# Attention phase of a fused LM-layer kernel: scratch output of the row-maximum pass, and the waits ahead of the per-head loads

A Trainium2 kernel in raw Bass, reviewed for correctness before it was run.

## The reference

~~~python
import numpy as np
import jax
import jax.numpy as jnp
def _softmax(x, axis=-1):
    return jax.nn.softmax(x, axis=axis)
def _gelu(x):
    return jax.nn.gelu(x, approximate=True)
def _silu(x):
    return jax.nn.silu(x)
def _sigmoid(x):
    return jax.nn.sigmoid(x)
def _layernorm(x, axis=-1, eps=1e-05):
    m = jnp.mean(x, axis=axis, keepdims=True)
    v = jnp.var(x, axis=axis, keepdims=True)
    return (x - m) / jnp.sqrt(v + eps)
def _scatter_add(tgt, idx, src, axis=0):
    return tgt.at[idx].add(src)
def _segment_sum(src, seg, n):
    return jax.ops.segment_sum(src, seg, n)
kernel_name = 'mk_lm_tower_d1_tok_ids4096_r4_ce0cf0'
def setup_inputs(seed: int=0):
    np.random.seed(seed)
    _w = jnp.asarray
    def _rec_inputs():
        import jax
        import jax.numpy as jnp
        _rk = jax.random.key(seed)
        x = jax.random.randint(jax.random.fold_in(_rk, 1), (1, 2048), 0, 31993, jnp.int32)
        mask_BS_i1_0 = jnp.where(jnp.ones((1, 2048), dtype=bool), 1, 0).astype(jnp.int32)
        mask_BS_i0_1 = jnp.where(jnp.ones((1, 2048), dtype=bool), 0, 1).astype(jnp.int32)
        return (x, mask_BS_i1_0, mask_BS_i0_1)
    x, mask_BS_i1_0, mask_BS_i0_1 = _rec_inputs()
    def _L0_tok_setup():
        import jax, jax.numpy as jnp
        import numpy as np
        V, D, R = (8000, 1024, 128)
        B, S = (2, 1024)
        SCALE = 2.0
        PAD = 0
        key = jax.random.key(seed)
        ks = jax.random.split(key, 12)
        inp = {'x': jax.random.randint(ks[0], (B, S), 0, V, dtype=jnp.int32), 'cl_mask': jax.random.randint(ks[1], (B, S), 0, 2, dtype=jnp.int32), 'lm_mask': jax.random.randint(ks[2], (B, S), 0, 2, dtype=jnp.int32), 'cl_prime_mask': jax.random.randint(ks[3], (B, S), 0, 2, dtype=jnp.int32), 'weight': jax.random.normal(ks[4], (V, D), dtype=jnp.float32) * 0.02, 'lora_A_cl': jax.random.normal(ks[5], (V, R), dtype=jnp.float32) * 0.02, 'lora_B_cl': jax.random.normal(ks[6], (R, D), dtype=jnp.float32), 'lora_A_lm': jax.random.normal(ks[7], (V, R), dtype=jnp.float32) * 0.02, 'lora_B_lm': jax.random.normal(ks[8], (R, D), dtype=jnp.float32), 'lora_A_cl_prime': jax.random.normal(ks[9], (V, R), dtype=jnp.float32) * 0.02, 'lora_B_cl_prime': jax.random.normal(ks[10], (R, D), dtype=jnp.float32)}
        return inp
    _L0_tok_all = _L0_tok_setup()
    _L0_tok_in = {k: v for k, v in _L0_tok_all.items() if k in ('weight', 'lora_A_cl', 'lora_B_cl', 'lora_A_lm', 'lora_B_lm', 'lora_A_cl_prime', 'lora_B_cl_prime')}
    del _L0_tok_all
    def _L0_attn_setup():
        import jax, jax.numpy as jnp
        import numpy as np
        import math
        HIDDEN = 1024
        NUM_HEADS = 32
        HEAD_DIM = HIDDEN // NUM_HEADS
        SCALE = 1.0 / HEAD_DIM
        def _alibi_slopes(n_heads: int) -> np.ndarray:
            cp2 = 2 ** math.floor(math.log2(n_heads))
            base = 2 ** (-2 ** (-(math.log2(cp2) - 3)))
            slopes = base ** np.arange(1, cp2 + 1, dtype=np.float32)
            if cp2 != n_heads:
                extra_base = 2 ** (-2 ** (-(math.log2(2 * cp2) - 3)))
                n_rem = min(cp2, n_heads - cp2)
                extra = extra_base ** np.arange(1, 1 + 2 * n_rem, 2, dtype=np.float32)
                slopes = np.concatenate([slopes, extra])
            return slopes.astype(np.float32)
        key = jax.random.key(seed)
        k1, k2, k3, k4, k5 = jax.random.split(key, 5)
        B, S = (2, 512)
        return {'hidden_states': jax.random.normal(k1, (B, S, HIDDEN), dtype=jnp.float32), 'w_attn': jax.random.normal(k2, (HIDDEN, 3 * HIDDEN), dtype=jnp.float32) * 0.02, 'b_attn': jnp.zeros((3 * HIDDEN,), dtype=jnp.float32), 'w_proj': jax.random.normal(k3, (HIDDEN, HIDDEN), dtype=jnp.float32) * 0.02, 'b_proj': jnp.zeros((HIDDEN,), dtype=jnp.float32)}
    _L0_attn_all = _L0_attn_setup()
    _L0_attn_in = {k: v for k, v in _L0_attn_all.items() if k in ('w_attn', 'b_attn', 'w_proj', 'b_proj')}
    del _L0_attn_all
    def _L0_ffn_setup():
        import jax, jax.numpy as jnp
        import numpy as np
        SCALING = 32.0 / 16.0
        key = jax.random.key(seed)
        ks = jax.random.split(key, 7)
        B, T, D, O, R, E = (4, 512, 1024, 1024, 16, 8)
        x = jax.random.normal(ks[0], (B, T, D), dtype=jnp.float32)
        base_W = jax.random.normal(ks[1], (O, D), dtype=jnp.float32) * D ** (-0.5)
        base_b = jax.random.normal(ks[2], (O,), dtype=jnp.float32) * 0.01
        router_W = jax.random.normal(ks[3], (2 * E - 1, D), dtype=jnp.float32) * D ** (-0.5)
        router_b = jax.random.normal(ks[4], (2 * E - 1,), dtype=jnp.float32) * 0.01
        A = jax.random.normal(ks[5], (E, R, D), dtype=jnp.float32) * D ** (-0.5)
        Bm = jax.random.normal(ks[6], (E, O, R), dtype=jnp.float32) * R ** (-0.5)
        assigned_idx = 0
        others = [i for i in range(E) if i != assigned_idx]
        expert_map = jnp.array([assigned_idx] * E + others, dtype=jnp.int32)
        return {'x': x, 'base_W': base_W, 'base_b': base_b, 'router_W': router_W, 'router_b': router_b, 'A': A, 'B': Bm, 'expert_map': expert_map}
    _L0_ffn_all = _L0_ffn_setup()
    _L0_ffn_in = {k: v for k, v in _L0_ffn_all.items() if k in ('base_W', 'base_b', 'router_W', 'router_b', 'A', 'B', 'expert_map')}
    del _L0_ffn_all
    return {'x': x, 'mask_BS_i1_0': mask_BS_i1_0, 'mask_BS_i0_1': mask_BS_i0_1, 'L0_tok_weight': _L0_tok_in['weight'], 'L0_tok_lora_A_cl': _L0_tok_in['lora_A_cl'], 'L0_tok_lora_B_cl': _L0_tok_in['lora_B_cl'], 'L0_tok_lora_A_lm': _L0_tok_in['lora_A_lm'], 'L0_tok_lora_B_lm': _L0_tok_in['lora_B_lm'], 'L0_tok_lora_A_cl_prime': _L0_tok_in['lora_A_cl_prime'], 'L0_tok_lora_B_cl_prime': _L0_tok_in['lora_B_cl_prime'], 'L0_attn_w_attn': _L0_attn_in['w_attn'], 'L0_attn_b_attn': _L0_attn_in['b_attn'], 'L0_attn_w_proj': _L0_attn_in['w_proj'], 'L0_attn_b_proj': _L0_attn_in['b_proj'], 'L0_ffn_base_W': _L0_ffn_in['base_W'], 'L0_ffn_base_b': _L0_ffn_in['base_b'], 'L0_ffn_router_W': _L0_ffn_in['router_W'], 'L0_ffn_router_b': _L0_ffn_in['router_b'], 'L0_ffn_A': _L0_ffn_in['A'], 'L0_ffn_B': _L0_ffn_in['B'], 'L0_ffn_expert_map': _L0_ffn_in['expert_map']}
def reference(x, mask_BS_i1_0, mask_BS_i0_1, L0_tok_weight, L0_tok_lora_A_cl, L0_tok_lora_B_cl, L0_tok_lora_A_lm, L0_tok_lora_B_lm, L0_tok_lora_A_cl_prime, L0_tok_lora_B_cl_prime, L0_attn_w_attn, L0_attn_b_attn, L0_attn_w_proj, L0_attn_b_proj, L0_ffn_base_W, L0_ffn_base_b, L0_ffn_router_W, L0_ffn_router_b, L0_ffn_A, L0_ffn_B, L0_ffn_expert_map):
    import jax
    import jax.numpy as jnp
    def _L0_tok_ref(x, cl_mask, lm_mask, cl_prime_mask, weight, lora_A_cl, lora_B_cl, lora_A_lm, lora_B_lm, lora_A_cl_prime, lora_B_cl_prime):
        import jax, jax.numpy as jnp
        import numpy as np
        V, D, R = (8000, 1024, 128)
        B, S = (2, 1024)
        SCALE = 2.0
        PAD = 0
        result = weight[x]
        for A, Bm, m in ((lora_A_cl, lora_B_cl, cl_mask), (lora_A_lm, lora_B_lm, lm_mask), (lora_A_cl_prime, lora_B_cl_prime, cl_prime_mask)):
            after_A = A[x * m]
            result = result + SCALE * jnp.einsum('bsr,rd->bsd', after_A, Bm)
        return result
    def _L0_attn_ref(hidden_states, w_attn, b_attn, w_proj, b_proj):
        import jax, jax.numpy as jnp
        import numpy as np
        import math
        HIDDEN = 1024
        NUM_HEADS = 32
        HEAD_DIM = HIDDEN // NUM_HEADS
        SCALE = 1.0 / HEAD_DIM
        def _alibi_slopes(n_heads: int) -> np.ndarray:
            cp2 = 2 ** math.floor(math.log2(n_heads))
            base = 2 ** (-2 ** (-(math.log2(cp2) - 3)))
            slopes = base ** np.arange(1, cp2 + 1, dtype=np.float32)
            if cp2 != n_heads:
                extra_base = 2 ** (-2 ** (-(math.log2(2 * cp2) - 3)))
                n_rem = min(cp2, n_heads - cp2)
                extra = extra_base ** np.arange(1, 1 + 2 * n_rem, 2, dtype=np.float32)
                slopes = np.concatenate([slopes, extra])
            return slopes.astype(np.float32)
        B, S, _ = hidden_states.shape
        H, D = (NUM_HEADS, HEAD_DIM)
        qkv = hidden_states @ w_attn + b_attn
        q, k, v = jnp.split(qkv, 3, axis=-1)
        q = q.reshape(B, S, H, D)
        k = k.reshape(B, S, H, D)
        v = v.reshape(B, S, H, D)
        scores = jnp.einsum('bqhd,bkhd->bhqk', q, k) * SCALE
        slopes = jnp.asarray(_alibi_slopes(H))
        pos = jnp.arange(S)
        rel = pos[None, :] - pos[:, None]
        bias = slopes[:, None, None] * rel[None, :, :]
        causal = rel <= 0
        scores = jnp.where(causal[None, None], scores + bias[None], -jnp.inf)
        attn = jax.nn.softmax(scores, axis=-1)
        out = jnp.einsum('bhqk,bkhd->bqhd', attn, v).reshape(B, S, HIDDEN)
        return out @ w_proj + b_proj
    def _L0_ffn_ref(x, base_W, base_b, router_W, router_b, A, B, expert_map):
        import jax, jax.numpy as jnp
        import numpy as np
        SCALING = 32.0 / 16.0
        E = A.shape[0]
        base_out = jnp.einsum('btd,od->bto', x, base_W) + base_b
        logits = jnp.einsum('btd,nd->btn', x, router_W) + router_b
        probs = jax.nn.softmax(logits, axis=-1)
        topk_p, topk_i = jax.lax.top_k(probs, E)
        mapped = expert_map[topk_i]
        onehot = (mapped[..., None] == jnp.arange(E)).astype(x.dtype)
        w = jnp.einsum('btk,btke->bte', topk_p, onehot)
        h = jnp.einsum('btd,erd->bter', x, A)
        lora = jnp.einsum('bter,eor->bto', h * w[..., None], B) * SCALING
        return base_out + lora
    h = _L0_tok_ref(x, mask_BS_i1_0, mask_BS_i0_1, mask_BS_i0_1, L0_tok_weight, L0_tok_lora_A_cl, L0_tok_lora_B_cl, L0_tok_lora_A_lm, L0_tok_lora_B_lm, L0_tok_lora_A_cl_prime, L0_tok_lora_B_cl_prime)
    h = h + _L0_attn_ref(_layernorm(h, axis=-1), L0_attn_w_attn, L0_attn_b_attn, L0_attn_w_proj, L0_attn_b_proj)
    h = h + _L0_ffn_ref(_layernorm(h, axis=-1), L0_ffn_base_W, L0_ffn_base_b, L0_ffn_router_W, L0_ffn_router_b, L0_ffn_A, L0_ffn_B, L0_ffn_expert_map)
    return h
_drawn_inputs = setup_inputs
def setup_inputs(seed=0):
    import zlib
    import numpy as np
    out = dict(_drawn_inputs(seed))
    spreads = {'L0_attn_b_attn': (0.0, 0.1), 'L0_attn_b_proj': (0.0, 0.1)}
    factors = {'L0_ffn_base_b': 8.0, 'L0_ffn_router_b': 8.0}
    for name, (base, spread) in spreads.items():
        noise = np.random.default_rng([zlib.crc32(name.encode()), seed]).standard_normal(out[name].shape)
        drawn = base * np.exp(spread * noise) if base else spread * noise
        out[name] = jnp.asarray(drawn.astype(out[name].dtype))
    for name, factor in factors.items():
        out[name] = (out[name] * factor).astype(out[name].dtype)
    return out
~~~

## The kernel before

This version failed with a data race:

~~~text
RaceCondition: Single-core race (core 0)
WRITE(unread) without proper synchronization with prior op WRITE(unread) which is DVE instruction #389, but this WRITE is only synchronized with DVE instructions through #387.
Prior Instruction I-4821 : DVE TENSOR_TENSOR_REDUCE_ADD_MAX wait:S[item_done]>=1 out=[dt.float32@unread_set:[[1024, 128], [1, 1024]], dt.float32@top_set+6:[[32, 128], [1, 1]]] in=[dt.float32@p_s0_set:[[1024, 128], [1, 1024]], dt.float32@bias_set:[[2048, 128], [1, 1024]], -1000000000000000000000000000000000000, 1] isa_opcode=174 verify=True op_name=TENSOR_TENSOR_REDUCE_ADD_MAX rd1_en=True subdim=0 shape=CustomDveShape.TTSS imm2=0.0 row=1 perf_max=0 stateful=False 
Current Instruction I-4823 : DVE TENSOR_TENSOR_REDUCE_ADD_MAX wait:S[item_done]>=2 out=[dt.float32@unread_set:[[1024, 128], [1, 1024]], dt.float32@top_set+7:[[32, 128], [1, 1]]] in=[dt.float32@p_s1_set:[[1024, 128], [1, 1024]], dt.float32@bias_set+1024:[[2048, 128], [1, 1024]], -1000000000000000000000000000000000000, 1] isa_opcode=174 verify=True op_name=TENSOR_TENSOR_REDUCE_ADD_MAX rd1_en=True subdim=0 shape=CustomDveShape.TTSS imm2=0.0 row=1 perf_max=0 stateful=False 
~~~

Parts that the change does not touch are left out, as marked.

~~~python
from contextlib import ExitStack
import numpy as np
import concourse.bass as bass
from concourse import mybir
F32 = mybir.dt.float32
F32R = mybir.dt.float32r
I32 = mybir.dt.int32
ALU = mybir.AluOpType
ACT = mybir.ActivationFunctionType
AX_X = mybir.AxisListType.X
P = 128
T = 2048
NT = T // P
D = 1024
KT = D // P
HALF = 512
V = 8000
R = 128
LORA = 3
TOK_SCALE = 2.0
EPS = 1e-5
H = 32
HD = D // H
QG = 4
NG = NT // QG
ATT_SCALE = 1.0 / HD
CHUNK = 1024
MASKED = -1.0e36
E = 8
ER = 128
NR = 2 * E - 1
ZW = ER + NR + 1
FFN_SCALE = 2.0
# ... lines 34 to 39 left out
def after(eng, sem, value):
    if isinstance(value, int) and value <= 0:
        return
    eng.wait_ge(sem, value)
def after_plainly(eng, passed, sem, value):
    after(eng, sem, value)
    if not isinstance(value, int):
        eng.sem_inc(passed, 1)
class Chain:
    def __init__(self, eng, sem, passed=None):
        self.eng, self.sem, self.passed, self.base, self.n, self.per = eng, sem, passed, 0, 0, None
    def begin(self, i):
        if self.per is None and not (isinstance(i, int) and i == 0):
# ... lines 53 to 59 left out
    def link(self, ins, plainly=False):
        self.n += 1
        ins.then_inc(self.sem, 1)
        if plainly:
            after_plainly(self.eng, self.passed, self.sem, self.base + self.n)
        else:
            self.eng.wait_ge(self.sem, self.base + self.n)
# ... lines 67 to 72 left out
def phase_embed(nc, a, xh, xl, ident, ident_made):
    with ExitStack() as ctx:
        sb = lambda n, s, d=F32: ctx.enter_context(nc.sbuf_tensor(n, s, d))
        ps = lambda n, s: ctx.enter_context(nc.psum_tensor(n, s, F32))
        sem = lambda n: ctx.enter_context(nc.semaphore(n))
# ... lines 78 to 131 left out
        def _(pool):
            passed = nc.alloc_semaphore("passed1")
# ... lines 134 to 138 left out
            def tile(i):
                for b in range(2):
                    t = 2 * i + b
                    after_plainly(pool, passed, gathered[b], 48 * i)
                    pool.tensor_copy(row_now[b][:], rows[:, bass.ds(t, 1), :].rearrange("p a k -> p (a k)")).then_inc(row_copied, 1)
                    after(pool, at_done, t - 1)
                    after(pool, xn_ready, t - 1)
                    after(pool, h_stored[b], 16 * i)
                    after_plainly(pool, passed, row_copied, t + 1)
                    for k, (table, dst) in enumerate(((a["tok_w"], w_row[b][:]), (a["tok_a1"], a_row[b][:, 0:R]),
                                                      (a["tok_a2"], a_row[b][:, R:LORA * R]))):
# ... lines 150 to 153 left out
        def _(dve):
            passed = nc.alloc_semaphore("passed2")
# ... lines 156 to 165 left out
            dve.tensor_tensor(lb_l[:], lb_raw[:], wide(lb_h[:]), ALU.subtract).then_inc(lb_split, 1)
            ln = Chain(dve, ln_step, passed)
            def split_xt(t, b, col):
                after(dve, xt_high, t + 1)
# ... lines 170 to 257 left out
def phase_qkv(nc, a, xh, xl, ident):
    with ExitStack() as ctx:
        sb = lambda n, s, d=F32: ctx.enter_context(nc.sbuf_tensor(n, s, d))
        ps = lambda n, s: ctx.enter_context(nc.psum_tensor(n, s, F32))
        sem = lambda n: ctx.enter_context(nc.semaphore(n))
        NB = T // HALF
        TB = HALF // P
        w_raw = [sb(f"wq_raw{b}", [P, KT, P]) for b in range(3)]
        w_h = [sb(f"wq_h{b}", [P, KT, P], F32R) for b in range(3)]
        w_l = [sb(f"wq_l{b}", [P, KT, P], F32R) for b in range(3)]
        bias = sb("qkv_bias", [P, 3, KT])
        y = [sb(f"y{k}", [P, HALF]) for k in range(2)]
        y_h = [sb(f"y_h{k}", [P, HALF], F32R) for k in range(NB)]
# ... lines 271 to 298 left out
        def _(sp):
            sp.dma_start(bias[:], a["b_qkv"]).then_inc(bias_in, 16)
            def load(i, b):
                after(sp, w_split, 3 * (i - 1) + b + 1)
# ... lines 303 to 324 left out
                after(act, y_done, NB * (3 * (i - 1) + b + 1))
                act.activation(w_h[b][:], w_raw[b][:], ACT.Copy).then_inc(w_high, 1)
            def results(i, b):
                for k in range(NB):
                    if b < 2:
                        act.wait_ge(y_biased, NB * (3 * i + b) + k + 1)
                        after(act, qk_stored[k], 32 * (2 * i + b))
                        act.activation(y_h[k][:], y[k % 2][:], ACT.Copy).then_inc(y_high, 1)
                    else:
                        act.wait_ge(vt_done, NB * i + k + 1)
                        after(act, v_stored[k % 2], 16 * (2 * i + k // 2))
                        act.activation(v_out[k % 2][:].rearrange("p a t d -> p t a d"), p_vt[k % 2][:].rearrange(
                            "p t (a d) -> p t a d", a=P // HD), ACT.Copy).then_inc(v_ready, 1)
            staggered(act, KT, weights, results)
        @block.vector
        def _(dve):
            dve.wait_ge(bias_in, 16)
            def weights(i, b):
                dve.wait_ge(w_high, 3 * i + b + 1)
                dve.tensor_tensor(w_l[b][:], w_raw[b][:], wide(w_h[b][:]), ALU.subtract).then_inc(w_split, 1)
            def results(i, b):
                for k in range(NB):
                    at = NB * (3 * i + b) + k
                    dve.wait_ge(y_done, at + 1)
                    if b == 2 and k >= 2:
                        dve.wait_ge(vt_done, NB * i + k - 1)
                    elif b == 0 and k < 2:
                        after(dve, vt_done, NB * (i - 1) + k + 3)
                    else:
                        dve.wait_ge(y_split, 2 * NB * i + NB * b + k - 1)
                    dve.tensor_scalar(y[k % 2][:], p_y[k][:], bias[:, b, bass.ds(i, 1)], ATT_SCALE if b == 0 else 1.0,
                                      ALU.add, ALU.mult).then_inc(y_biased, 1)
                    if b < 2:
                        dve.wait_ge(y_high, 2 * NB * i + NB * b + k + 1)
                        dve.tensor_tensor(y_l[k][:], y[k % 2][:], wide(y_h[k][:]), ALU.subtract).then_inc(y_split, 1)
            staggered(dve, KT, weights, results)
        @block.tensor
        def _(pe):
            def turn_v(i, k):
                pe.wait_ge(y_biased, NB * (3 * i + 2) + k + 1)
                after(pe, v_ready, NB * i + k - 1)
                for t in range(TB):
                    last = pe.transpose(p_vt[k % 2][:, t, :], y[k % 2][:, t * P:(t + 1) * P], ident[:])
                last.then_inc(vt_done, 1)
            def cols(i):
                for b in range(3):
                    g = 3 * i + b
                    pe.wait_ge(w_split, g + 1)
                    for k in range(NB):
                        after(pe, y_biased, NB * (g - 1) + k + 1)
                        n = slice(k * HALF, (k + 1) * HALF)
                        for c in range(KT):
                            last = product3(pe, p_y[k][:], w_h[b][:, c, :], w_l[b][:, c, :], xh[:, c, n], xl[:, c, n],
                                            c == 0, c == KT - 1)
                        last.then_inc(y_done, 1)
                        if b == 0 and not (isinstance(i, int) and i == 0):
                            turn_v(i - 1, k)
            repeat(pe, KT, cols, 2)
            for k in range(NB):
                turn_v(KT - 1, k)
class HeadPlan:
    LAG = 4
    RING = 5
    def __init__(self):
        self.groups = list(range(NG - 1, -1, -1))
        self.slots = [(u, g, k) for u, g in enumerate(self.groups) for k in range(QG * g + QG)]
        n = len(self.slots)
        self.ends = [max(i for i, x in enumerate(self.slots) if x[0] == u) for u in range(NG)]
        ahead = []
        for u, g in enumerate(self.groups):
            own = [("score", u, q, c) for q in range(QG - 1, -1, -1) for c in range(0, P * (QG * g + q + 1), CHUNK)]
            if u:
                own.insert(2, ("shift", u - 1))
            ahead += own
        ahead.append(("shift", NG - 1))
        cost = [min(CHUNK, self.width(x) - x[3]) // P if x[0] == "score" else 1 for x in ahead]
        self.ahead = ahead
        timed = [(sum(cost[:i]) * (n - 2) / sum(cost), x) for i, x in enumerate(ahead)]
        for u in range(NG):
            at = self.ends[u] + self.LAG + 2
            timed.append((at % n + 0.5, ("output", u, at // n)))
        self.items = [(int(t), x) for t, x in sorted(timed, key=lambda y: y[0])]
        self.high = ["A" if i % 2 else "D" for i in range(n)]
        self.low = ["D" if i % 8 == 3 else "P" for i in range(n)]
    def width(self, x):
        return P * (QG * self.groups[x[1]] + x[2] + 1)
    def present(self, h):
        first, last = isinstance(h, int) and h == 0, isinstance(h, int) and h == H - 1
        return [(t, x) for t, x in self.items
                if not (first and x[0] == "output" and x[2]) and not (last and x[0] != "output")]
    def period(self, h):
        if isinstance(h, int) and h == -1:
            return [(0, x, i) for i, x in enumerate(self.ahead)]
        late = sum(1 for _, x in self.items if x[0] == "output" and x[2])
        base = len(self.ahead) + (len(self.items) * h - late if not isinstance(h, int) or h else 0)
        return [(t, x, base + i) for i, (t, x) in enumerate(self.present(h))]
    def buffer(self, h, i):
        late = sum(1 for _, x in self.items if x[0] == "output" and x[2])
        if isinstance(h, int) and h <= 0:
            return (i + (len(self.ahead) if h == 0 else 0)) % 2
        return (len(self.ahead) - late + i) % 2
def back(h, s, by, n):
    return (h, s - by) if s >= by else (h - 1, s - by + n)
def phase_attention(nc, a, o, ident):
    plan = HeadPlan()
    N = len(plan.slots)
    NI = len(plan.items)
    assert NI % 2 == 0 and N % plan.RING == 0 and N % 2 == 0 and NG % 2 == 0 and len(plan.ahead) % 2 == 0
    BF16 = mybir.dt.bfloat16
    ROWS = 3 * HD
    VC = 2 * HD + 1
    OC = 80
    DIAG = (NT - 1) * P
    MID = HALF // 2
    DELTAS = NT
    with ExitStack() as ctx:
        sb = lambda n, s, d=F32: ctx.enter_context(nc.sbuf_tensor(n, s, d))
        ps = lambda n, s: ctx.enter_context(nc.psum_tensor(n, s, F32))
        sem = lambda n: ctx.enter_context(nc.semaphore(n))
        slopes = sb("slopes", [P, H])
        rel = sb("rel", [P, T])
        bias = sb("bias", [P, T])
        pos = sb("pos", [P, DELTAS + QG])
        spos = [sb(f"spos{b}", [P, DELTAS + QG]) for b in range(3)]
        ident_b = sb("ident_b", [P, P], BF16)
        mask_b = sb("mask_b", [P, P], BF16)
        qs = [sb(f"qs{b}", [P, T], F32R) for b in range(3)]
        ks = [sb(f"ks{b}", [P, T], F32R) for b in range(3)]
        v_raw = [sb(f"v_raw{b}", [P, NT, HD]) for b in range(3)]
        vs = [sb(f"vs{b}", [P, NT, VC], F32R) for b in range(3)]
        unread = sb("unread", [P, CHUNK])
        top = sb("top", [P, NG, QG, 2])
        peak = sb("peak1", [P, NG, QG])
        w = sb("w", [P, NG, QG])
        w_hl = sb("w_hl", [P, NG, QG, 2], F32R)
        pt = [sb(f"pt{k}", [P, HALF]) for k in range(plan.RING)]
        pt_h = [sb(f"pt_h{k}", [P, HALF], F32R) for k in range(plan.RING)]
        pt_l = [sb(f"pt_l{k}", [P, HALF], F32R) for k in range(plan.RING)]
        ot = [sb(f"ot{k}", [VC, HALF]) for k in range(2)]
        share = sb("share", [P, QG])
        osum = sb("osum", [P, QG, HD])
        p_s = [ps(f"p_s{k}", [P, CHUNK]) for k in range(2)]
        p_t = [ps(f"p_t{k}", [P, HALF]) for k in range(2)]
        p_o = [ps(f"p_o{k}", [P, HALF]) for k in range(2)]
        slopes_in = sem("slopes_in")
        tables_made = sem("tables_made")
        table_step = sem("table_step")
        stack_in = [sem(f"stack_in{b}") for b in range(3)]
        v_in = [sem(f"v_in{b}") for b in range(3)]
        bias_made = sem("bias_made")
        spos_made = sem("spos_made")
        vs_step = sem("vs_step")
        item_done = sem("item_done")
        item_used = sem("item_used")
        w_step = sem("w_step")
        w_made = sem("w_made")
        st_done = sem("st_done")
        exp_done = sem("exp_done")
        high_a = sem("high_a")
        high_d = sem("high_d")
        low_p = sem("low_p")
        low_d = sem("low_d")
        pv_done = sem("pv_done")
        ot_copied = sem("ot_copied")
        o_made = sem("o_made")
        block = ctx.enter_context(nc.Block())
        def heads(eng, body):
            for h in range(2):
                body(h, h % 3)
            with eng.Fori(0, (H - 5) // 3) as i:
                for b in range(3):
                    body(i * 3 + (2 + b), (2 + b) % 3)
            for h in range(H - 3, H):
                body(h, h % 3)
        def count(kinds, kind, h, s):
            return kinds.count(kind) * h + kinds[:s + 1].count(kind)
        def high_ready(eng, h, s):
            eng_high = {"A": high_a, "D": high_d}[plan.high[s]]
            after(eng, eng_high, count(plan.high, plan.high[s], h, s))
        def low_ready(eng, h, s):
            eng_low = {"P": low_p, "D": low_d}[plan.low[s]]
            after(eng, eng_low, count(plan.low, plan.low[s], h, s))
        def exists(h):
            return not isinstance(h, int) or h >= 0
        def masked_columns(g, k):
            return P * max(0, k - QG * g)
        @block.sync
        def _(sp):
            sp.dma_start(slopes[:], a["slopes"]).then_inc(slopes_in, 16)
            passed = nc.alloc_semaphore("passed_sp")
            def load(h, b):
                row = bass.ds(h * HD, HD)
                for n, (q, k) in enumerate((("qh", "kh"), ("ql", "kh"), ("qh", "kl"))):
                    sp.dma_start(wide(qs[b][n * HD:(n + 1) * HD, :]), a[q][row, :]).then_inc(stack_in[b], 16)
                    sp.dma_start(wide(ks[b][n * HD:(n + 1) * HD, :]), a[k][row, :]).then_inc(stack_in[b], 16)
                sp.dma_start(v_raw[b][:].rearrange("p t d -> p (t d)"),
                             a["v_dram"][bass.ds(h, 1)].rearrange("a p t d -> (a p) (t d)")).then_inc(v_in[b], 48)
            load(0, 0)
            load(1, 1)
            def period(h, b):
                if isinstance(h, int) and h + 2 >= H:
                    return
                after(sp, st_done, N * h)
                after_plainly(sp, passed, vs_step, 2 * h)
                load(h + 2, (b + 2) % 3)
            heads(sp, period)
        @block.gpsimd
        def _(pool):
            step = Chain(pool, table_step)
            step.link(pool.iota(rel[:], pattern=[[1, T]], base=-DIAG, channel_multiplier=-1,
                                allow_small_or_imprecise_dtypes=True))
            step.link(pool.affine_select(out=rel[:], in_=rel[:], compare_op=ALU.is_ge, fill=MASKED, base=DIAG,
                                         pattern=[[-1, T]], channel_multiplier=1))
            step.link(pool.iota(pos[:, 0:DELTAS], pattern=[[P, DELTAS]], base=-(DELTAS - QG) * P - MID, channel_multiplier=1,
                                allow_small_or_imprecise_dtypes=True))
            step.link(pool.iota(pos[:, DELTAS:], pattern=[[P, QG]], base=-MID, channel_multiplier=1,
                                allow_small_or_imprecise_dtypes=True))
            step.link(pool.tensor_copy(ident_b[:], ident[:]))
            step.link(pool.memset(mask_b[:], 0.0))
            step.link(pool.affine_select(out=mask_b[:], in_=mask_b[:], compare_op=ALU.is_ge, fill=MASKED, base=0,
                                         pattern=[[1, P]], channel_multiplier=-1))
            for b in range(3):
                step.link(pool.memset(wide(ks[b][ROWS:ROWS + 2, :]), 1.0))
                step.link(pool.memset(wide(vs[b][:, :, 2 * HD:VC]), 1.0))
            pool.sem_inc(tables_made, 1)
            def period(h, _):
                for s in range(N):
                    if plan.low[s] != "P":
                        continue
                    u, g, k = plan.slots[s]
                    c = masked_columns(g, k)
                    r = s % plan.RING
                    after(pool, exp_done, N * h + s + 1)
                    high_ready(pool, h, s)
                    before = back(h, s, plan.RING, N)
                    after(pool, pv_done, N * before[0] + before[1] + 1)
                    pool.tensor_tensor(pt_l[r][:, c:], pt[r][:, c:], wide(pt_h[r][:, c:]), ALU.subtract).then_inc(low_p, 1)
            heads(pool, period)
        @block.vector
        def _(dve):
            passed = nc.alloc_semaphore("passed_dve")
            dve.wait_ge(slopes_in, 16)
            dve.wait_ge(tables_made, 1)
            def tables(h, b):
                slope = slopes[:, bass.ds(h, 1)]
                if not isinstance(h, int) or h:
                    dve.wait_ge(item_used, plan.period(h - 1)[0][2])
                dve.tensor_scalar(bias[:], rel[:], slope, None, ALU.mult).then_inc(bias_made, 1)
                dve.tensor_scalar(spos[b][:], pos[:], slope, None, ALU.mult).then_inc(spos_made, 1)
                dve.wait_ge(v_in[b], (h - b) * 16 + 48)
                after(dve, pv_done, N * (h - 2))
                dve.tensor_copy(vs[b][:, :, 0:HD], v_raw[b][:]).then_inc(vs_step, 1)
                dve.wait_ge(vs_step, 2 * h + 1)
                dve.tensor_tensor(vs[b][:, :, HD:2 * HD], v_raw[b][:], wide(vs[b][:, :, 0:HD]), ALU.subtract).then_inc(vs_step, 1)
            def score(h, b, x, n, buf):
                _, u, q, c = x
                g = plan.groups[u]
                width = min(CHUNK, plan.width(x) - c)
                off = DIAG - (plan.width(x) - P) + c
                pieces = [y for y in plan.ahead if y[0] == "score"]
                if x == pieces[0]:
                    dve.wait_ge(bias_made, h + 1)
                after_plainly(dve, passed, item_done, n + 1)
                dve.tensor_tensor_reduce(unread[:, 0:width], p_s[buf][:, 0:width], bias[:, off:off + width], 1.0, MASKED,
                                         ALU.add, ALU.max, top[:, u, q, c // CHUNK:c // CHUNK + 1]).then_inc(item_used, 1)
                if x != [y for y in pieces if y[1] == u][-1]:
                    return
                dve.wait_ge(item_used, n + 1)
                m = top[:, u, :, 0]
                if g >= NG // 2:
                    dve.tensor_reduce(peak[:, u, :], top[:, u, :, :], AX_X, ALU.max).then_inc(w_step, 1)
                    dve.wait_ge(w_step, (3 * NG - NG // 2) * h + 3 * u + 1)
                    m = peak[:, u, :]
                done = (3 * NG - NG // 2) * h + sum(3 if y >= NG // 2 else 2 for y in plan.groups[:u + 1])
                after(dve, w_made, NG * (h - 1) + u + 1)
                dve.scalar_tensor_tensor(out=w[:, u, :], in0=m, scalar=-1.0, in1=spos[b][:, DELTAS:], op0=ALU.mult,
                                         op1=ALU.subtract).then_inc(w_step, 1)
                dve.wait_ge(w_step, done - 1)
                dve.tensor_copy(w_hl[:, u, :, 0], w[:, u, :]).then_inc(w_step, 1)
                dve.wait_ge(w_step, done)
                dve.tensor_tensor(w_hl[:, u, :, 1], w[:, u, :], wide(w_hl[:, u, :, 0]), ALU.subtract).then_inc(w_made, 1)
            def shift(h, b, x, n, buf):
                g = plan.groups[x[1]]
                dve.wait_ge(item_done, n + 1)
                dve.tensor_copy(qs[b][ROWS:ROWS + 2, g * HALF:(g + 1) * HALF], p_s[buf][0:2, 0:HALF]).then_inc(item_used, 1)
            def output(h, x, n, buf):
                g = plan.groups[x[1]]
                got = p_s[buf][:, 0:QG * OC].rearrange("p (q c) -> p q c", q=QG)
                U = NG * h + x[1]
                dve.wait_ge(item_done, n + 1)
                after(dve, o_made, U)
                dve.reciprocal(share[:], got[:, :, 2 * HD])
                dve.tensor_reduce(osum[:], got[:, :, 0:2 * HD].rearrange("p q (a d) -> p q d a", a=2), AX_X, ALU.add).then_inc(item_used, 1)
                dve.wait_ge(item_used, n + 1)
                dve.tensor_tensor(o[:, QG * g:QG * g + QG, bass.ds(h * HD, HD)], osum[:],
                                  share[:].unsqueeze(2).to_broadcast([P, QG, HD]), ALU.mult).then_inc(o_made, 1)
            def item(h, b, x, n, buf):
                if x[0] == "score":
                    score(h + 1, (b + 1) % 3, x, n, buf)
                elif x[0] == "shift":
                    shift(h + 1, (b + 1) % 3, x, n, buf)
                else:
                    output(h - x[2], x, n, buf)
            def part(h, s):
                if not exists(h):
                    return
                u, g, k = plan.slots[s]
                c = masked_columns(g, k)
                r = s % plan.RING
                before = back(h, s, plan.RING, N)
                if plan.high[s] == "D" or plan.low[s] == "D":
                    dve.wait_ge(exp_done, N * h + s + 1)
                    after(dve, pv_done, N * before[0] + before[1] + 1)
                if plan.high[s] == "D":
                    dve.tensor_copy(pt_h[r][:, c:], pt[r][:, c:]).then_inc(high_d, 1)
                if plan.low[s] == "D":
                    high_ready(dve, h, s)
                    dve.tensor_tensor(pt_l[r][:, c:], pt[r][:, c:], wide(pt_h[r][:, c:]), ALU.subtract).then_inc(low_d, 1)
            tables(0, 0)
            for _, x, n in plan.period(-1):
                item(-1, 2, x, n, n % 2)
            def period(h, b):
                if not (isinstance(h, int) and h == H - 1):
                    tables(h + 1, (b + 1) % 3)
                items = plan.period(h)
                for s in range(N):
                    for i, (t, x, n) in enumerate(items):
                        if t == s:
                            item(h, b, x, n, plan.buffer(h, i))
                    part(*back(h, s, 1, N))
            heads(dve, period)
            part(H - 1, N - 1)
            for i, (x, n) in enumerate(tail(plan)):
                output(H - 1, x, n, plan.buffer(H - 1, len(plan.present(H - 1)) + i))
        @block.scalar
        def _(act):
            def exponentials(h, b, s):
                u, g, k = plan.slots[s]
                c = masked_columns(g, k)
                r = s % plan.RING
                if s == 0:
                    act.wait_ge(spos_made, h + 1)
                before = back(h, s, plan.RING, N)
                if exists(before[0]):
                    low_ready(act, *before)
                at = k - QG * g + DELTAS - QG
                act.wait_ge(st_done, N * h + s + 1)
                act.activation(pt[r][:, c:], p_t[s % 2][:, c:], ACT.Exp, bias=spos[b][:, at:at + 1]).then_inc(exp_done, 1)
                if plan.high[s] == "A":
                    after(act, pv_done, N * before[0] + before[1] + 1)
                    act.activation(pt_h[r][:, c:], p_t[s % 2][:, c:], ACT.Exp, bias=spos[b][:, at:at + 1]).then_inc(high_a, 1)
            def copy_out(h, u):
                if not exists(h):
                    return
                act.wait_ge(pv_done, N * h + plan.ends[u] + 1)
                after(act, o_made, NG * h + u - 1)
                act.activation(ot[u % 2][:], p_o[u % 2][0:VC, :], ACT.Copy).then_inc(ot_copied, 1)
            def period(h, b):
                for s in range(N):
                    exponentials(h, b, s)
                    for u in range(NG):
                        at = plan.ends[u] + plan.LAG
                        if at % N == s:
                            copy_out(h - at // N, u)
            heads(act, period)
            for u in range(NG):
                if plan.ends[u] + plan.LAG >= N:
                    copy_out(H - 1, u)
        @block.tensor
        def _(pe):
            passed = nc.alloc_semaphore("passed_pe")
            pe.wait_ge(tables_made, 1)
            def score(h, b, x, buf):
                _, u, q, c0 = x
                end = min(c0 + CHUNK, plan.width(x))
                base = plan.width(x) - P
                if x == plan.ahead[0]:
                    pe.wait_ge(stack_in[b], (h - b) * 32 + 96)
                for c in range(c0, end, HALF):
                    n = min(HALF, end - c)
                    last = pe.matmul(p_s[buf][:, c - c0:c - c0 + n], qs[b][0:ROWS, base:base + P], ks[b][0:ROWS, c:c + n],
                                     start=True, stop=True)
                return last
            def turn_shift(h, x, buf):
                u = x[1]
                pe.wait_ge(w_made, NG * h + u + 1)
                for q in range(QG):
                    last = pe.transpose(p_s[buf][0:2, q * P:(q + 1) * P], wide(w_hl[:, u, q, :]), ident[:])
                return last
            def turn_out(h, x, buf):
                u = x[1]
                after_plainly(pe, passed, ot_copied, NG * h + u + 1)
                for q in range(QG):
                    last = pe.transpose(p_s[buf][:, q * OC:q * OC + VC], ot[u % 2][:, q * P:(q + 1) * P], ident[0:VC, 0:VC])
                return last
            def item(h, b, x, n, buf):
                after(pe, item_used, n - 1)
                if x[0] == "score":
                    last = score(h + 1, (b + 1) % 3, x, buf)
                elif x[0] == "shift":
                    last = turn_shift(h + 1, x, buf)
                else:
                    last = turn_out(h - x[2], x, buf)
                last.then_inc(item_done, 1)
            def key_scores(h, b, s):
# ... lines 730 to 741 left out
                if k >= QG * g:
                    last = pe.matmul(p_t[s % 2][:, c:c + P], ident_b[:], mask_b[:], start=False, stop=True)
                last.then_inc(st_done, 1)
            def weigh(h, b, s):
                if not exists(h):
# ... lines 747 to 785 left out
def phase_project(nc, a, o, norm, ident):
    with ExitStack() as ctx:
        sb = lambda n, s, d=F32: ctx.enter_context(nc.sbuf_tensor(n, s, d))
        ps = lambda n, s: ctx.enter_context(nc.psum_tensor(n, s, F32))
        sem = lambda n: ctx.enter_context(nc.semaphore(n))
        w_raw = [sb(f"wp_raw{k}", [P, D]) for k in range(2)]
        w_h = sb("wp_h", [P, KT, D], F32R)
        w_l = sb("wp_l", [P, KT, D], F32R)
        bias = sb("p_bias", [P, D])
        h_in = [sb(f"h_in{b}", [P, D]) for b in range(2)]
        o_now = [sb(f"o_now{b}", [P, D]) for b in range(2)]
# ... lines 797 to 821 left out
        def _(sp):
            sp.dma_start(bias[:], a["b_proj"].to_broadcast([P, D])).then_inc(bias_in, 16)
            for k in range(KT):
                after(sp, w_split, k - 1)
# ... lines 826 to 833 left out
        def _(pool):
# ... lines 835 to 839 left out
            def tile(i):
                for b in range(2):
# ... lines 842 to 844 left out
                    pool.wait_ge(h_loaded[b], 16 * i + 16)
                    pool.tensor_tensor(h_in[b][:], h_in[b][:], bias[:], ALU.add).then_inc(h_biased, 1)
            repeat(pool, NT // 2, tile)
        @block.scalar
# ... lines 849 to 866 left out
        def _(dve):
            passed = nc.alloc_semaphore("passed6")
            ln = Chain(dve, ln_step, passed)
            def low(t, b):
                dve.wait_ge(at_high, t + 1)
# ... lines 872 to 876 left out
            def tile(i):
                ln.begin(i)
                for b in range(2):
# ... lines 880 to 885 left out
                    dve.tensor_tensor(o[:, bass.ds(t, 1), :].rearrange("p a d -> p (a d)"), p_e[b][:], h_in[b][:], ALU.add
                                      ).then_inc(h2_ready, 1)
                    after_plainly(dve, passed, h2_ready, t + 1)
                    for k in range(2):
                        ins = dve.bn_stats(stats[:, k, :], o[:, bass.ds(t, 1), k * HALF:(k + 1) * HALF].rearrange("p a d -> p (a d)"))
# ... lines 891 to 921 left out
def phase_ffn(nc, a, o, norm, ident):
    with ExitStack() as ctx:
        sb = lambda n, s, d=F32: ctx.enter_context(nc.sbuf_tensor(n, s, d))
        ps = lambda n, s: ctx.enter_context(nc.psum_tensor(n, s, F32))
        sem = lambda n: ctx.enter_context(nc.semaphore(n))
        RAW = KT * ZW
# ... lines 928 to 934 left out
        weights = ([(a["w_z"], RAW, z_h[:].rearrange("p k n -> p (k n)"), z_l[:].rearrange("p k n -> p (k n)"))]
                   + [(a["w_base"][k * P:(k + 1) * P, :], D, w_h[:, k, :], w_l[:, k, :]) for k in range(KT)]
                   + [(a["w_lora"], D, l_h[:], l_l[:])])
        bias = sb("f_bias", [P, D])
        r_bias = sb("r_bias", [P, NR])
        emap = sb("emap", [P, NR], I32)
# ... lines 941 to 991 left out
        def _(sp):
            sp.dma_start(r_bias[:], a["b_router"].to_broadcast([P, NR])).then_inc(small_in, 16)
            sp.dma_start(emap[:], a["expert_map"].to_broadcast([P, NR])).then_inc(small_in, 16)
            sp.dma_start(bias[:], a["b_base"].to_broadcast([P, D])).then_inc(bias_in, 16)
            for n, (src, w, _, _) in enumerate(weights):
                after(sp, w_split, n - 1)
# ... lines 998 to 1007 left out
        def _(pool):
            pool.wait_ge(bias_in, 16)
            def tile(i):
                for b in range(2):
# ... lines 1012 to 1014 left out
                    after(pool, out_ready, t - 1)
                    pool.tensor_tensor(rest[b][:], o[:, bass.ds(t, 1), :].rearrange("p a d -> p (a d)"), bias[:], ALU.add
                                       ).then_inc(rest_ready, 1)
            repeat(pool, NT // 2, tile)
        @block.scalar
        def _(act):
# ... lines 1021 to 1028 left out
            def tile(i):
                for b in range(2):
                    t = 2 * i + b
                    act.wait_ge(logit_ready, t + 1)
                    act.activation(ex[:], logit[:], ACT.Exp, bias=peak[:, 1:2], accum_out=ex_sum[:, 0:1]).then_inc(exp_ready, 1)
                    if not last_tile(i, t):
                        high(t + 1, 1 - b)
# ... lines 1036 to 1040 left out
        def _(dve):
            passed = nc.alloc_semaphore("passed7")
# ... lines 1043 to 1060 left out
            low(0, 0)
            r = Chain(dve, route, passed)
            def tile(i):
                r.begin(i)
# ... lines 1065 to 1129 left out
def build(nc, a):
    with ExitStack() as ctx:
        ident = ctx.enter_context(nc.sbuf_tensor("ident", [P, P], F32))
        norm = ctx.enter_context(nc.sbuf_tensor("norm", [P, NT, 2], F32))
        ident_made = ctx.enter_context(nc.semaphore("ident_made"))
        with ExitStack() as front:
            xh = front.enter_context(nc.sbuf_tensor("xh", [P, KT, T], F32R))
            xl = front.enter_context(nc.sbuf_tensor("xl", [P, KT, T], F32R))
            phase_embed(nc, a, xh, xl, ident, ident_made)
            phase_qkv(nc, a, xh, xl, ident)
        o = ctx.enter_context(nc.sbuf_tensor("o", [P, NT, D], F32))
# ... lines 1141 to 1143 left out
def kernel(x, mask_BS_i1_0, mask_BS_i0_1, L0_tok_weight, L0_tok_lora_A_cl, L0_tok_lora_B_cl, L0_tok_lora_A_lm,
# ... lines 1145 to 1173 left out
    for name, v in ins.items():
        v = np.ascontiguousarray(v)
        arrays["in_" + name] = v
        a[name] = nc.dram_tensor("in_" + name, v.shape, mybir.dt.from_np(v.dtype), kind="ExternalInput").ap()
    for name in ("qh", "ql", "kh", "kl"):
        a[name] = nc.dram_tensor(name + "_scratch", (D, T), F32, kind="Internal").ap()
    a["v_dram"] = nc.dram_tensor("v_scratch", (H, P, NT, HD), F32, kind="Internal").ap()
    a["h_dram"] = nc.dram_tensor("h_scratch", (NT, P, D), F32, kind="Internal").ap()
    a["out"] = nc.dram_tensor("out_dram", (NT, P, D), F32, kind="ExternalOutput").ap()
# ... lines 1183 to 1186 left out
~~~

## The change

The row-maximum pass of attention runs a fused add-and-max on VectorE over each score chunk in PSUM. Only the maximum is kept, and the elementwise result goes to a scratch tile that nothing reads. The scratch now has two copies, chosen by the same `buf` that selects the PSUM score buffer, so that neighbouring chunks write to different memory and the existing PE handshake orders reuse. The sync engine also takes its `st_done` wait in the standalone form already used for `vs_step` before it loads the head two ahead.

~~~diff
--- before.py
+++ after.py
@@ -451,9 +451,9 @@
         qs = [sb(f"qs{b}", [P, T], F32R) for b in range(3)]
         ks = [sb(f"ks{b}", [P, T], F32R) for b in range(3)]
         v_raw = [sb(f"v_raw{b}", [P, NT, HD]) for b in range(3)]
         vs = [sb(f"vs{b}", [P, NT, VC], F32R) for b in range(3)]
-        unread = sb("unread", [P, CHUNK])
+        unread = [sb(f"unread{k}", [P, CHUNK]) for k in range(2)]
         top = sb("top", [P, NG, QG, 2])
         peak = sb("peak1", [P, NG, QG])
         w = sb("w", [P, NG, QG])
         w_hl = sb("w_hl", [P, NG, QG, 2], F32R)
@@ -523,9 +523,9 @@
             load(1, 1)
             def period(h, b):
                 if isinstance(h, int) and h + 2 >= H:
                     return
-                after(sp, st_done, N * h)
+                after_plainly(sp, passed, st_done, N * h)
                 after_plainly(sp, passed, vs_step, 2 * h)
                 load(h + 2, (b + 2) % 3)
             heads(sp, period)
         @block.gpsimd
@@ -584,9 +584,9 @@
                 pieces = [y for y in plan.ahead if y[0] == "score"]
                 if x == pieces[0]:
                     dve.wait_ge(bias_made, h + 1)
                 after_plainly(dve, passed, item_done, n + 1)
-                dve.tensor_tensor_reduce(unread[:, 0:width], p_s[buf][:, 0:width], bias[:, off:off + width], 1.0, MASKED,
+                dve.tensor_tensor_reduce(unread[buf][:, 0:width], p_s[buf][:, 0:width], bias[:, off:off + width], 1.0, MASKED,
                                          ALU.add, ALU.max, top[:, u, q, c // CHUNK:c // CHUNK + 1]).then_inc(item_used, 1)
                 if x != [y for y in pieces if y[1] == u][-1]:
                     return
                 dve.wait_ge(item_used, n + 1)
~~~

## The check

The check is the build for the chip, then a run in the instruction-level simulator with its race detector on. The run must end, and the outputs must be finite and agree with the reference within bounds. The ways it can end:

A. it passes
B. a data race: two accesses to the same memory (SBUF, PSUM or DRAM) that nothing orders, a PSUM bank conflict among them
C. a semaphore race: a wait that different increments can meet, or an increment or clear that is not ordered with a wait and can change what the wait sees
D. deadlock or hang: instructions wait on each other for ever, whether the build finds the cycle, the simulator stops, or the run times out
E. NaN or inf turns up in an output or on the way
F. wrong values: finite, but they differ from the reference by more than the check allows
G. a read of memory that was never written or still holds another tile's data, or an access out of bounds
H. the build refuses the kernel: no space, an operand or instruction that the hardware rules do not allow, or a check of the builder such as low-precision accumulation
I. the chip stops the program with an error

## The review, before the run

**1. `unread[buf]`, the reported race.** Only VectorE writes it and nothing reads it, so the one hazard is write after write. In the old code items 0 and 1 wrote the same bytes. PE's `after(pe, item_used, n - 1)` asks nothing for n = 0 or 1, so no chain existed.

Same-buffer items are now n and n+2. PE item n+2 waits for `item_used` ≥ n+1, which item n's reduce posts. PE then posts `item_done` = n+3, and VectorE waits for that through `after_plainly(dve, passed, item_done, n + 1)`. The earlier write is ordered by way of PE. A shift or output item in between still takes part in the chain, because each item increments both semaphores once.

**2. Parity of `buf`.** The score chunks number 8+8+4+4 = 24. Four shifts make `ahead` 28, and four outputs make 32 items. Output slots are 21, 33, 41 and 45 against N = 40, so `late` = 2.
- Period −1 uses n%2.
- Period 0 starts at n = 28 with 30 items.
- Period 1 starts at 58 = 28+32−2.
- Each later period adds 32.

`plan.buffer` agrees with n%2 everywhere, the symbolic loop included.

**3. Other VectorE-on-VectorE hazards, since the detector does not trust program order alone between two conflicting VectorE accesses.**
- `bias`: rewritten after `item_used` reaches the first index of the current period, so all its readers are done. The first chunk waits for `bias_made`.
- `spos[b]`: its VectorE reader follows `dve.wait_ge(item_used, n + 1)`, posted by a later instruction. ScalarE readers of head h−3 are covered by the `exp_done` wait for slot 38 of head h−2.
- `top`, `peak`, `w`, `w_hl`: `w_step` gets 3+3+2+2 = 10 per head, matching `3 * NG - NG // 2`. The partial targets 1, 4 and `done` = 3, 6, 8, 10 fit. `w_made` guards reuse.
- `share`, `osum`: `after(dve, o_made, U)` covers reuse, and the wait on `item_used` covers the read.
- `vs`: `vs_step` 2h+1 orders the halves. `pv_done` N(h−2) covers the PE readers of head h−3.

**4. Cross-engine rings.** `pt`, `pt_h` and `pt_l` have five slots. Reuse waits for `low_ready` or `pv_done` of slot s−5, and 40 is a multiple of 5. `ot` reuse waits for `o_made` ≥ 4h+u−1, which covers the PE transpose two outputs earlier. The shift rows 96–97 of `qs` are written after a PE item that follows the last use by head h−3.

**5. The loads.** `load(h + 2)` overwrites head h−1's slot. `st_done` ≥ 40h and `vs_step` ≥ 2h cover its readers. The targets on `stack_in` and `v_in` are 96 and 48 per round. The added `sem_inc` raises `passed_sp`, which nothing visible awaits: 2 × 27 increments in all.

**6. Space.** The second scratch copy costs 4 KiB per partition. Attention needs about 129 KB, with `o` at 64 KiB plus `ident` and `norm`, roughly 195 KB in all. The Trainium skill's SBUF page gives about 208 KiB usable. PSUM is unchanged at 4+2+2 = 8 banks.

**7. Values and deadlock.** The scratch is never read, so the arithmetic does not change. The added wait form introduces no new dependence. `LAG = 4` against five ring slots, with outputs at `ends + 6`, shows no cycle in the visible code.

**Least trusted.** The old run stopped at item 1, so nearly all of attention and both later phases are unproven by that run. The PE bodies of `key_scores` and `weigh` are partly hidden. They must wait for the second `p_t` read (`high_a`), for `ot_copied` before reusing `p_o`, and for the shift copies. A missing wait there would be another data race.

Chances: A 0.64, B 0.17, C 0.04, D 0.05, E 0.01, F 0.05, G 0.01, H 0.02, I 0.01.

Forecast: A.

## The result

The version passed the check.

## Why

**The scratch output.** The failed run names two VectorE writes to `unread_set`, with `top_set+6` and `top_set+7`, waiting for `item_done` 1 and 2. Those are the two chunks of row block q = 3 in the first group: items 0 and 1 of the period before head 0. The two `top` columns differ, so only the scratch collided.

PE's `after(pe, item_used, n - 1)` asks for nothing at n = 0 or 1, since `after` returns on a value of zero or less. For larger n it still lets PE run one item ahead, so it never orders VectorE's item n behind item n−1. The tool message ("only synchronized with DVE instructions through #387") shows that the order of code on one engine did not count.

With `unread[buf]`, the next item that can write the same copy is item n+2 (a shift or an output there writes no scratch). When it is a score chunk:
- PE starts item n+2 only at `item_used` ≥ n+1, which item n's reduce posts.
- PE then raises `item_done` to n+3.
- VectorE's `after_plainly(dve, passed, item_done, n + 1)`, taken for item n+2, waits for exactly that.

The two edits are the whole difference between a run that stopped on this race and one that passed. The first edit removes the overlap that was named.

**Why the index must be `buf`.** The handshake counts items, not chunks. `buf` equals the item number modulo 2: 28 items run ahead, period 0 has 30, and later periods start at 58 and step by 32, all even.

An index of `c // CHUNK` would look natural, but the last two groups have one chunk per row block. There, neighbouring score items would both write copy 0, unordered as before (not run).

**Score buffers and bias.** The same handshake guards `p_s[buf]`: PE overwrites it only after the VectorE reader two items back. `bias` has one copy. It is rewritten only after `dve.wait_ge(item_used, plan.period(h - 1)[0][2])`, when every item of earlier periods is finished. A target of one item fewer would leave the last item of the period before uncovered; that matters only if that item reads `bias` (not run).

**The loads.** `load(h + 2, (b + 2) % 3)` overwrites the slot of head h−1. `st_done` ≥ 40h covers that head's key scores on PE, and `vs_step` ≥ 2h covers both reads of `v_raw`. The semaphores that the loads raise get 96 and 48 per round of three heads, which matches `(h - b) * 32 + 96` and `(h - b) * 16 + 48`.

The new `after_plainly` adds a `sem_inc` after a symbolic wait. The loop has nine trips of three heads, so `passed_sp` receives 54 increments from the two calls. No printed line waits for it.

**Space.** The second copy costs 4 KiB per partition. By the review's count the phase stays near 195 KB, and the build accepted it.

**Not settled.** No run takes one edit without the other. Whether the `st_done` edit was needed, or only made the two waits alike, is therefore open. The failed run says nothing of what lay beyond its stop. The pass covers the rest as a whole, including the partly omitted `key_scores` and `weigh`, but it does not show which of their waits carry the order.

## On a chip

The page "ScalarE: Activation LUTs" of the Trainium skill says the chip's `exp` is a table fit, measured up to 165 ULP off for inputs in [1,2). Nothing shown says whether the simulator models those tables, so the error margin of the `ACT.Exp` steps on a chip stays open. Speed is not measured by this check either.

## The review in hindsight

The forecast was right, and the step that decided it was the chain for items n and n+2: "PE item n+2 waits for `item_used` ≥ n+1, which item n's reduce posts." It did not stop at the fact that two copies exist. It then checked that `buf` equals the item number modulo 2 through the short first period and the symbolic loop, without which the chain would not apply.

One point is thinner than it should be. The review explains the old race only by items 0 and 1, where PE's wait is skipped. The same gap stood between any neighbouring score items with no further wait between them, because PE's wait for item n reaches no further than item n−2. Saying so would have shown why an index by item parity works and an index by chunk is not enough.

It also found the new `st_done` form harmless but gave no reason for it, and the runs shown give none.

The 0.17 on a data race rested on the partly hidden PE bodies, a fair place for doubt.

## What to carry to other kernels

A scratch output that nothing reads still needs ordering between its writers: the race detector refused two writes to it by one engine. When such a buffer is doubled, pick the copy with the index that the existing handshake counts. Then work through, with numbers, that the producer's wait for item n+2 depends on the consumer's increment for item n, and that the consumer's own write for item n+2 waits for the producer's increment for that item. Check the parity of that index across short first periods and into symbolic loops.
